# A change to a kernel

A Trainium2 kernel in raw Bass. Each change is traced through the code before it is run; then its result is given, and at the end why.

## The inputs

From the reference program:

~~~python
kernel_name = 'mk_conv_attn_hybrid_d2_conv_nhwc128_r4_65f8a1'
~~~

The reference program's inputs, by name, type and shape:

~~~text
x: float32 [8, 16, 16, 32]
L0_conv_w_in: float32 [32, 32]
L0_conv_b_in: float32 [32]
L0_conv_dw_w: float32 [3, 3, 1, 32]
L0_conv_dw_b: float32 [32]
L0_conv_ln_g: float32 [32]
L0_conv_ln_b: float32 [32]
L0_conv_w_off: float32 [32, 144]
L0_conv_b_off: float32 [144]
L0_conv_w_msk: float32 [32, 72]
L0_conv_b_msk: float32 [72]
L0_conv_w_out: float32 [32, 32]
L0_conv_b_out: float32 [32]
L1_ffn_router_w: float32 [32, 8]
L1_ffn_router_b: float32 [8]
L1_ffn_expert_w: float32 [8, 32, 32]
L1_ffn_expert_b: float32 [8, 32]
~~~

## The kernel

This version passes the check below. Parts that the changes do not touch are left out, as marked.

~~~python
from contextlib import ExitStack
import concourse.bass as bass
from concourse import mybir
F32 = mybir.dt.float32
I32 = mybir.dt.int32
ALU = mybir.AluOpType
ACT = mybir.ActivationFunctionType
AX = mybir.AxisListType.X
NI, H, W, C = 8, 16, 16, 32
P = NI * H
G, GC = 8, 4
K = 3
NP = K * K
NOFF, NMSK = 2 * NP * G, NP * G
NPROJ = NOFF + NMSK
PAD = 2 * NI
D = K
TW = 2 * K - 1
NX = 4
CHUNKS = tuple((x0, NX) for x0 in range(0, W, NX))
NCH = len(CHUNKS)
NJ = W * G
SLOTS = 3
PADY = K - 1
HP = H + 2 * PADY
VECTOR_PAIRS = ((0, 0), (1, 0), (0, 1), (0, 2), (1, 1), (1, 2))
POOL_PAIRS = ((2, 0), (2, 1), (2, 2))
PAIRS_OF_ROW = (((0, 0),), ((1, 0), (0, 1)), ((0, 2), (2, 0), (1, 1)), ((2, 1), (1, 2)), ((2, 2),))
PIECES = (((0, 2), (2, 5)), ((0, 5),), ((0, 5),), ((0, 5),), ((0, 2), (2, 4), (4, 5)))
HALVES = 2
GA = 2
GI = NI // GA
GT = GI * HALVES
NT = NI * HALVES
NE = 8
GN_EPS, CONV_EPS, LN_EPS = 1e-5, 1e-6, 1e-5
SCORE_BOUND = float(C)
LOG_EXP = "natural_log_exp_and_others"
OUT_OF_RACE = -1e30
WARM = {"start": 5, "group sums": 5, "squares": 4, "normalised": 1, "hats": 22, "layer norm": 5,
        "projection weights": 1}
def bcast(ap, dim, n):
    shape = list(ap.shape)
    return ap.unsqueeze(dim).to_broadcast(shape[:dim] + [n] + shape[dim:])
def hybrid_block(nc, a, out):
    with ExitStack() as ctx:
        def sb(name, shape, dt=F32):
            return ctx.enter_context(nc.sbuf_tensor(name, shape, dt))
        def sem(name):
            return ctx.enter_context(nc.semaphore(name))
# ... lines 51 to 64 left out
        ident = wide_ident[:, PAD:PAD + P]
        same_channel = sb("same_channel", [P, C])
        chan_mean = sb("chan_mean", [P, 4, C])
        quad_mask = sb("quad_mask", [P, 4])
# ... lines 69 to 131 left out
        image_all = sb("image_all", [P, H, W * C])
        image_flat = image_all[:, :, :].rearrange("p y j -> p (y j)")
        taps = image_flat[:, 0:SLOTS * TW * GC * P].rearrange("p (k t c j) -> p k t c j", k=SLOTS, t=TW, c=GC)
        tok = sb("tok", [P, NT, C])
        tok_s = sb("tok_s", [P, NT])
        tok_c = sb("tok_c", [P, NT, C])
        tok_q = sb("tok_q", [P, NT, C])
        tok_v = sb("tok_v", [P, NT])
        tok_d = sb("tok_d", [P, NT])
        tok_r = sb("tok_r", [P, NT])
        lnT = sb("lnT", [P, GA, HALVES, P])
        x_ctok = sb("x_ctok", [P, NT, C])
        w_mean = sb("w_mean", [P, 4])
        w_out_c = sb("w_out_c", [P, 4, C])
        same_quad = sb("same_quad", [P, 4, C])
        probs = image_all[:, 0:H // 2, :].rearrange("p y j -> p (y j)").rearrange(
            "p (n h s) -> p n h s", n=NI, h=HALVES)
        att_d = sb("att_d", [P, NT])
        att_r = sb("att_r", [P, NT])
        late = prod[:, :, :, :, :].rearrange("p a b k j -> p (a b k j)")
        def late_part(i):
            return late[:, i * NT * C:(i + 1) * NT * C]
        sqT = late_part(1).rearrange("p (a t) -> p a t", a=GA)
        rT = late_part(7).rearrange("p (a t) -> p a t", a=GA)
        tok2 = late_part(0).rearrange("p (t c) -> p t c", c=C)
        attT = late_part(5).rearrange("p (a t) -> p a t", a=GA)
        att = late_part(6).rearrange("p (t c) -> p t c", c=C)
        ln2T = late_part(2).rearrange("p (a h t) -> p a h t", a=GA, h=HALVES)
        logit = sb("logit", [P, NT, NE])
        lsame = sb("lsame", [P, NT, NE])
        first = sb("first", [P, NT, NE])
        second = sb("second", [P, NT, NE])
        l_rest = sb("l_rest", [P, NT, NE])
# ... lines 165 to 172 left out
        ps = ctx.enter_context(nc.psum_tensor("ps", [P, 8, 512], F32))
        image_dram = nc.dram_tensor("image_dram", [P, W * C], F32).ap()
# ... lines 175 to 181 left out
        (xT_done, vec_T, ln_T, x_mean, x_var, conv_done, x_proj_done, conv_T, proj_done, coef_done, image_T, flag_sum,
         taps_used, samp_T, conv_out, tokT_done, varT_done, ln_back, scores_done, pv_done, att_done, ln2T_done, logits_done,
         gateT_done, experts_done, residual_done, bias_done) = (
            sem(n) for n in ("xT_done", "vec_T", "ln_T", "x_mean", "x_var", "conv_done", "x_proj_done", "conv_T",
                             "proj_done", "coef_done", "image_T", "flag_sum", "taps_used", "samp_T", "conv_out",
                             "tokT_done", "varT_done", "ln_back", "scores_done", "pv_done", "att_done", "ln2T_done", "logits_done", "gateT_done",
                             "experts_done", "residual_done", "bias_done"))
        (tap_cols_ready, vec_cols_ready, ln_cols_ready, gn_rstd_ready, conv_squared, conv_rstd_ready, x_proj_ready, lower_ready, gT_ready, probs_ready, abs_ready,
         my_ready, over_ready, sampT_ready, sqT_ready, rT_ready, exp_done, attT_ready, ln2T_ready,
         tok2_squared, tok2_rstd_ready, gap_exp, gateT_ready, act_gated, result_ready) = (
            sem(n) for n in ("tap_cols_ready", "vec_cols_ready", "ln_cols_ready", "gn_rstd_ready", "conv_squared", "conv_rstd_ready", "x_proj_ready", "lower_ready",
                             "gT_ready", "probs_ready", "abs_ready", "my_ready", "over_ready", "sampT_ready",
                             "sqT_ready", "rT_ready", "exp_done", "attT_ready", "ln2T_ready",
                             "tok2_squared", "tok2_rstd_ready", "gap_exp", "gateT_ready", "act_gated", "result_ready"))
        (centring_ready, chan_mean_ready, x_summed, x_segments, x_normed, conv_summed, conv_normed,
         logits_read, upper_ready, last_hats, first_my, rden_ready, vector_weighted, image_ready, flag_ready, taps_ready, far_done, w_out_c_ready, samp_ready, sampT_copied, tok_ready, tok_centred, lnT_ready, att_ready,
         tok2_centred, tok2_summed, logits_kept, gap_ready, chosen, rtotal_ready, gate_s_ready, gated_ready, vector_summed, last_result_ready) = (
            sem(n) for n in ("centring_ready", "chan_mean_ready", "x_summed", "x_segments", "x_normed",
                             "conv_summed", "conv_normed", "logits_read", "upper_ready", "last_hats", "first_my", "rden_ready", "vector_weighted", "image_ready",
                             "flag_ready", "taps_ready", "far_done", "w_out_c_ready", "samp_ready", "sampT_copied", "tok_ready", "tok_centred",
                             "lnT_ready", "att_ready", "tok2_centred", "tok2_summed", "logits_kept", "gap_ready",
                             "chosen", "rtotal_ready", "gate_s_ready", "gated_ready", "vector_summed", "last_result_ready"))
        block = ctx.enter_context(nc.Block())
        def pbank(b, n=512, at=0):
            return ps[:, b, at:at + n]
        proj_ps = ps[:, :, :].rearrange("p b (t j) -> p (b t) j", t=2)
        CHUNK_SLOT = (12, 8, 4, 0)
        ACT_LOWER = (2, 3)
        COEF = (0, 2)
        MY = (4, 5)
        SAMPLED, SPARE = 6, 7
        SAMP_T = (7, 1, 2, 3)
        TOK_T, VAR_T = (5, 0), (4, 1)
        CONV_OUT, PV = 2, 6
        SCORE = (4, 5, 6, 7, 0, 1, 2, 3)
        LN_BACK = 4
        EXPERT = (5, 3, 4, 1, 0, 3, 4, 2)
        EXPERT_ORDER = (0, 1, 2, 3, 4, 7, 5, 6)
        GATE_T = 5
        ACT_GATED = (3, 7)
        VECTOR_GATED = (0, 1, 2, 4, 5, 6)
        POOL_SUMS = ((0, 0, 2), (1, 0, 2))
        def pixels_of(ty):
            lo, hi = max(0, K - 1 - ty), min(H, H + K - 1 - ty)
            return lo, hi
        def columns_of(ch):
            x0, nx = CHUNKS[ch]
            return slice(x0 * G, (x0 + nx) * G)
        def offsets_of(ch):
            slot = CHUNK_SLOT[ch]
            return proj_ps[:, slot:slot + NX, 0:NOFF].rearrange("p x (s g) -> p x s g", g=G)
        def hats_of(ch, d):
            return hat[:, :, d, columns_of(ch)].rearrange("p s (x g) -> p x s g", g=G)
        def my_bank(i):
            return pbank(MY[i % 2], K * NJ).rearrange("p (k j) -> p k j", k=K)
        def y_weights(engine, ky, dy, dst):
            return engine.tensor_tensor(dst, prob[:, ky:NP:K, :], hat[:, NP + ky:2 * NP:K, dy, :], ALU.mult)
        def x_weights(engine, ky, dy, rows):
            return engine.tensor_tensor(prod[:, ky, dy].rearrange("p (k d) j -> p k d j", d=D), bcast(rows, 2, D),
                                        hat[:, ky:NP:K, :, :], ALU.mult)
        def coef_rows(ty, t0, t1):
            b = COEF[ty % len(COEF)]
            return ps[:, b:b + 2, :].rearrange("p b j -> p (b j)")[:, t0 * P:t1 * P]
        def pieces_ready(ty, piece):
            return sum(len(p) for p in PIECES[:ty]) + piece + 1
        sampled = pbank(SAMPLED, GC * NJ).rearrange("p (c j) -> p j c", c=GC)
        def tokens_of(t, ga, side):
            return t.rearrange("n y (b s h) c -> s (y b) n (h c)", s=2, h=HALVES)[side, :, ga * GI:(ga + 1) * GI, :]
        def on_chip(buf, ga, side):
            return buf[64 * side:64 * side + 64, ga, :, :, :].rearrange("p n h c -> p n (h c)")
        def gated_by_channel(ga, q0, q1):
            return gated[:, ga, q0:q1, :, :, :].rearrange("p q h e c -> p (q h) (e c)").rearrange("p t (c e) -> p t c e", e=NE)
        @block.sync
        def _(sp):
# ... lines 256 to 275 left out
            sp.dma_start(router_b_all[:, :], a["router_b"].unsqueeze(0).to_broadcast([P, NE])).then_inc(late_in, 16)
            sp.wait_ge(image_ready, 1)
            for tx in (0, 1, 3, 4):
                lo, hi = max(0, G * (K - 1 - tx)), min(P, P + G * (K - 1 - tx))
                shift = G * (tx - (K - 1))
                sp.dma_start(images[lo:hi, tx, :, :, :], images[lo + shift:hi + shift, K - 1, :, :, :]).then_inc(img_in, 16)
            sp.wait_ge(flag_ready, 1)
            far = sp.value_load(flag[0:1, 0:1], min_val=0, max_val=1)
            with sp.If(far > 0):
# ... lines 285 to 295 left out
            sp.dma_start(tokens_of(out, 1, 0), on_chip(result, 1, 0)).then_inc(stored, 16)
            sp.wait_ge(stored, GA * 2 * 16)
        @block.gpsimd
        def _(g):
            count = [0]
            def then(ins):
                count[0] += 1
                ins.then_inc(pool_step, 1)
                g.wait_ge(pool_step, count[0])
            def where(view, pattern, base, mult, op, fill):
                return g.affine_select(out=view, in_=view, compare_op=op, fill=fill, base=base,
                                       pattern=pattern, channel_multiplier=mult)
# ... lines 308 to 339 left out
                ins = g.tensor_scalar(proj_w[:, q, NOFF:NPROJ].rearrange("p (s g) -> p s g", g=G),
                                      proj_raw[:, NOFF:NPROJ].rearrange("p (g s) -> p s g", g=G),
                                      proj_mask[:, q:q + 1], None, ALU.mult)
            ins.then_inc(proj_w_ready, 1)
            g.memset(images[:, K - 1, :, 0:PADY, :], 0.0)
            then(g.memset(images[:, K - 1, :, PADY + H:HP, :], 0.0))
            then(g.memset(images[0:32, 0:2, :, :, :], 0.0))
            then(g.memset(images[96:128, 3:5, :, :, :], 0.0))
            for ty in range(K - 1):
                ins = g.memset(taps[:, ty, :, :, 0:NI * pixels_of(ty)[0]], 0.0)
            ins.then_inc(edges_ready, 1)
            g.wait_ge(edges_ready, 1)
            g.wait_ge(tok_in, 5 * 16)
            xt = x_tok[:, :, :, :, :].rearrange("p a n h c -> p (a n h) c")
            g.tensor_tensor(xt, xt, bcast(b_out_all[:, :], 1, NT), ALU.add).then_inc(x_tok_ready, 1)
            g.tensor_scalar(same_quad[:, :, :], bcast(quad_mask[:, :], 2, C), 1.0, None, ALU.mult).then_inc(late_ready, 1)
            g.wait_ge(late_in, 8 * 16)
            g.tensor_tensor(w_out_bd[:, :, :], bcast(w_out4[:, :], 1, 4), bcast(quad_mask[:, :], 2, C),
                            ALU.mult).then_inc(late_ready, 1)
            g.tensor_tensor(router_bd[:, :, :], bcast(router4[:, :], 1, 4), bcast(quad_mask[:, :], 2, NE),
                            ALU.mult).then_inc(late_ready, 1)
            then(g.memset(tile_mask[:, :], 1.0))
            then(where(tile_mask[:, :], [[-NE, GT]], 0, 1, ALU.is_ge, 0.0))
            then(where(tile_mask[:, :], [[NE, GT]], NE - 1, -1, ALU.is_ge, 0.0))
            g.tensor_tensor(expert_b_bd[:, :, :], bcast(expert_b8[:, :], 1, GT),
                            bcast(tile_mask[:, :], 2, C), ALU.mult).then_inc(late_ready, 1)
            g.iota(priority[:, :], [[-1, NE]], base=NE, channel_multiplier=0,
                   allow_small_or_imprecise_dtypes=True)
            g.iota(coord_x[:, :].rearrange("p (i j x) -> p i j x", i=K, j=K),
                   [[1, K], [0, K], [1, W]], base=-1, channel_multiplier=0,
                   allow_small_or_imprecise_dtypes=True)
# ... lines 371 to 373 left out
            g.iota(pixel_no[:, :], [[1, W]], base=0, channel_multiplier=0,
                   allow_small_or_imprecise_dtypes=True).then_inc(late_ready, 1)
            for ch in range(NCH - 1):
                j = columns_of(ch)
                g.wait_ge(abs_ready, ch + 1)
                g.tensor_scalar(hat[:, :, 1, j], absoff[:, :, j], -1.0, 1.0, ALU.mult, ALU.add).then_inc(middle_ready, 1)
                if ch not in ACT_LOWER:
                    g.wait_ge(upper_ready, ch + 1)
                    g.tensor_tensor(hat[:, :, 0, j], absoff[:, :, j], hat[:, :, 2, j], ALU.subtract).then_inc(pool_lower_ready, 1)
            g.wait_ge(probs_ready, NCH)
            g.wait_ge(lower_ready, len(ACT_LOWER))
            g.wait_ge(pool_lower_ready, NCH - len(ACT_LOWER))
            g.wait_ge(upper_ready, NCH)
            def rows_for_vector(*numbers):
                for i in numbers:
                    y_weights(g, *VECTOR_PAIRS[i], my[:, VECTOR_PAIRS[i][0], VECTOR_PAIRS[i][1]]).then_inc(my_made, 1)
            def own_pair(i):
                ky, dy = POOL_PAIRS[i]
                then(y_weights(g, ky, dy, my[:, ky, dy]))
                x_weights(g, ky, dy, my[:, ky, dy]).then_inc(pool_weighted, 1)
            g.wait_ge(first_my, 1)
            rows_for_vector(1)
            g.wait_ge(last_hats, 1)
            g.wait_ge(middle_ready, NCH - 1)
            rows_for_vector(2, 3, 4)
# ... lines 399 to 416 left out
            for ga in range(GA):
                t = slice(ga * GT, (ga + 1) * GT)
                g.wait_ge(tok_centred, ga + 1)
                g.tensor_scalar(tok[:, t, :], tok[:, t, :], -1.0, None, ALU.add).then_inc(tok_less_ready, 1)
            for ga in range(GA):
                t = slice(ga * GT, (ga + 1) * GT)
                g.wait_ge(att_ready, ga + 1)
                g.wait_ge(tok_less_ready, ga + 1)
                g.tensor_tensor(tok2[:, t, :], att[:, t, :], tok[:, t, :], ALU.add).then_inc(tok2_ready, 1)
            g.wait_ge(rtotal_ready, 1)
            g.wait_ge(chosen, 1)
# ... lines 428 to 436 left out
        def _(pe):
            def keep_warm(bank, n):
                for _ in range(n):
                    pe.matmul(pbank(bank, P), ident, ident, start=True, stop=True)
# ... lines 441 to 447 left out
            pe.transpose(pbank(1, NP + 1), vec_rows[:, :, :].rearrange("r q c -> r (q c)"),
                         ident[0:NP + 1, 0:NP + 1]).then_inc(vec_T, 1)
            keep_warm(7, WARM["group sums"])
            def over_segments(at, even, odd):
                mean = chan_mean[:, :, :].rearrange("p q c -> p (q c)")
                pe.matmul(pbank(0, NI, at), mean, even, start=True, stop=False)
                return pe.matmul(pbank(0, NI, at), mean, odd, start=False, stop=True)
# ... lines 455 to 476 left out
            pe.wait_ge(ln_in, 2 * 16)
            pe.transpose(pbank(5, 2), ln_rows[:, :, :].rearrange("r q c -> r (q c)"), ident[0:2, 0:2]).then_inc(ln_T, 1)
            pe.wait_ge(ones_ready, 1)
            pe.wait_ge(w_in_ready, 1)
# ... lines 481 to 495 left out
            for ch, (x0, nx) in enumerate(CHUNKS):
                pe.wait_ge(gT_ready, (1, 2, 2, 3)[ch])
                if ch == 2:
                    pe.wait_ge(image_ready, 1)
                for i in range(nx):
                    x = x0 + i
# ... lines 502 to 504 left out
            def add_weights(ty):
                if ty >= len(COEF):
                    pe.wait_ge(taps_ready, pieces_ready(ty - len(COEF), len(PIECES[ty - len(COEF)]) - 1))
                first = [True, True]
                for ky, dy in PAIRS_OF_ROW[ty]:
                    if (ky, dy) in VECTOR_PAIRS:
                        pe.wait_ge(vector_weighted, VECTOR_PAIRS.index((ky, dy)) + 1)
                    else:
                        pe.wait_ge(pool_weighted, POOL_PAIRS.index((ky, dy)) + 1)
# ... lines 514 to 521 left out
            def add_taps(ty):
                for piece, (t0, t1) in enumerate(PIECES[ty]):
                    pe.wait_ge(taps_ready, pieces_ready(ty, piece))
                    for tx in range(t0, t1):
                        for c in range(GC):
                            last = NI * pixels_of(ty)[1]
                            ins = pe.matmul(ps[0:last, SAMPLED, c * NJ:(c + 1) * NJ], taps[:, ty % SLOTS, tx, c, 0:last], ident,
                                            start=(ty == 0 and tx == 0 and c == 0),
                                            stop=(ty == TW - 1 and tx == TW - 1), is_transpose=True,
                                            skip_group_check=True)
                ins.then_inc(taps_used, 1)
            pe.wait_ge(upper_ready, 1)
            pe.wait_ge(abs_ready, 1)
            for c in range(GC):
# ... lines 536 to 543 left out
            pe.wait_ge(x_proj_ready, 1)
            pe.matmul(ps[0:1, SPARE, 0:1], over_all[:, :], ones[:, 0:1], start=True, stop=True).then_inc(flag_sum, 1)
            add_taps(1)
            add_weights(3)
# ... lines 548 to 551 left out
            def centred_input(ga):
                for h in range(HALVES):
                    i = ga * GT + h * GI
                    pe.matmul(pbank(TOK_T[ga], P, h * P), x_ctok[:, i:i + GI, :], ident,
                              start=(h == 0), stop=False, skip_group_check=True)
            def tokens_channels_first(ga):
                for h in range(HALVES):
                    for side in range(2):
                        for q in range(GI):
                            ins = pe.matmul(pbank(TOK_T[ga], 64, h * P + side * 64)[q * C:(q + 1) * C, :],
                                            w_out_c[:, 2 * side + h, :], sampT[:, ga * GI + q, :, :], start=False,
                                            stop=(h == HALVES - 1 and side == 1), skip_group_check=True)
                ins.then_inc(tokT_done, 1)
            def variance(ga):
                pe.wait_ge(late_ready, 1)
                pe.wait_ge(sqT_ready, ga + 1)
                pe.matmul(pbank(VAR_T[ga], HALVES * P), same_quad[:, :, :], sqT[:, ga, :], start=True, stop=True).then_inc(varT_done, 1)
            pe.wait_ge(x_proj_ready, 1)
            pe.wait_ge(x_ctok_ready, GA)
            centred_input(0)
            for b in range(4):
                pe.wait_ge(samp_ready, b + 1)
                pe.transpose(pbank(SAMP_T[b], P), samp[:, b * 4 * G:(b + 1) * 4 * G, :].rearrange("p j c -> p (j c)"),
                             ident).then_inc(samp_T, 1)
            centred_input(1)
            pe.wait_ge(w_out_c_ready, 1)
            pe.wait_ge(sampT_ready, 2)
            pe.wait_ge(sampT_copied, 2)
            tokens_channels_first(0)
            tokens_channels_first(1)
            variance(0)
            variance(1)
            def tokens_first(ga):
                for side in range(2):
                    out_ps = ps[64 * side:64 * side + 64, CONV_OUT + ga, 0:GT * C].rearrange("p (h n c) -> p h n c", h=HALVES, n=GI)
                    for n in range(GI):
                        ins = pe.matmul(out_ps[:, :, n, :], sampT[:, ga * GI + n, :, :],
                                        w_out_bd[:, 2 * side:2 * side + 2, :], start=True, stop=True)
                ins.then_inc(conv_out, 1)
            def channels_first(bank, src, ga):
                for h in range(HALVES):
                    i = ga * GT + h * GI
                    t = pe.transpose(pbank(bank, P, h * P), src[:, i:i + GI, :], ident)
                return t
            def scores(ga):
                pe.wait_ge(lnT_ready, ga + 1)
                for q in range(GI):
                    if SCORE[ga * GI + q] >= CONV_OUT and ga == 1:
                        pe.wait_ge(tok_ready, SCORE[ga * GI + q] - CONV_OUT + 1)
                    for h in range(HALVES):
                        ins = pe.matmul(pbank(SCORE[ga * GI + q], 2 * P, h * 2 * P), lnT[q * C:(q + 1) * C, ga, h, :],
                                        lnT[q * C:(q + 1) * C, ga, :, :], start=True, stop=True)
                    if q % 2 == 1:
                        ins.then_inc(scores_done, 1)
            def values_back():
                pe.wait_ge(exp_done, 1)
                for ga in range(GA):
                    for h in range(HALVES):
                        ins = pe.transpose(pbank(LN_BACK, P, (ga * HALVES + h) * P), lnT[:, ga, h, :], ident)
                ins.then_inc(ln_back, 1)
            def weighted(ga):
                pe.wait_ge(exp_done, 2 + ga)
                pe.wait_ge(values_ready, ga + 1)
                for h in range(HALVES):
                    for q in range(GI):
                        ins = pe.matmul(ps[q * C:(q + 1) * C, PV + ga, 0:HALVES * P], tok_q[:, ga * GT + h * GI + q, :],
                                        probs[:, ga * GI + q, h, :], start=(h == 0), stop=(h == HALVES - 1))
                ins.then_inc(pv_done, 1)
            def att_to_tokens(ga):
                pe.wait_ge(attT_ready, ga + 1)
                for h in range(HALVES):
                    ins = pe.transpose(pbank(PV + ga, P, (HALVES + h) * P), attT[:, ga, h * P:(h + 1) * P], ident)
                ins.then_inc(att_done, 1)
            def router(ga):
                pe.wait_ge(ln2T_ready, ga + 1)
                for h in range(HALVES):
                    ins = pe.matmul(pbank(PV + ga, GI * NE, h * GI * NE), ln2T[:, ga, h, :], router_bd[:, :, :],
                                    start=True, stop=True)
                ins.then_inc(logits_done, 1)
            def residual(ga):
                pe.wait_ge(tok2_ready, ga + 1)
                pe.wait_ge(logits_kept, ga + 1)
                pe.matmul(pbank(PV + ga, GT * C), ident, tok2[:, ga * GT:(ga + 1) * GT, :], start=True, stop=False,
                          skip_group_check=True)
            def turn_gates():
                pe.wait_ge(gate_ready, 1)
                pe.wait_ge(gated_ready, 1)
                for ga in range(GA):
                    ins = pe.transpose(ps[0:GT * NE, GATE_T, ga * P:(ga + 1) * P], gate[:, ga * GT:(ga + 1) * GT, :], ident)
                ins.then_inc(gateT_done, 1)
            def chosen_bias(ga):
                pe.wait_ge(gateT_ready, 1)
                return pe.matmul(pbank(PV + ga, GT * C), gateT[:, ga, :], expert_b_bd[:, :, :], start=False, stop=(ga == 1),
                                 skip_group_check=True)
            def total(ga, q0, q1):
                return pbank(PV + ga, GT * C).rearrange("p (h q c) -> p h q c", h=HALVES, q=GI)[:, :, q0:q1, :]
            def experts(n):
                ga, q = n // GI, n % GI
                if n in (5, 6):
                    pe.wait_ge(gated_ready, n - 3)
                for h in range(HALVES):
                    ins = pe.matmul(pbank(EXPERT[n], NE * C, h * NE * C), ln2T[q * C:(q + 1) * C, ga, h, :],
                                    expert4[q * C:(q + 1) * C, :, :], start=True, stop=True)
                ins.then_inc(experts_done, 1)
            for ga in range(GA):
                tokens_first(ga)
                scores(ga)
            values_back()
            weighted(0)
            att_to_tokens(0)
            weighted(1)
            pe.wait_ge(tok2_centred, 1)
            channels_first(2, tok_c, 0).then_inc(ln2T_done, 1)
            att_to_tokens(1)
            pe.wait_ge(late_ready, 5)
            router(0)
            pe.wait_ge(tok2_centred, 2)
            channels_first(2, tok_c, 1).then_inc(ln2T_done, 1)
            router(1)
            for n in EXPERT_ORDER[:6]:
                experts(n)
            residual(0)
            residual(1)
            turn_gates()
            experts(5)
            experts(6)
            chosen_bias(0)
            pe.wait_ge(pair_summed, 1)
            pe.wait_ge(vector_summed, 2)
            pe.matmul(total(0, 0, GI), ident, moe[:, 0].rearrange("p q h c -> p h q c"), start=False, stop=True,
                      skip_group_check=True).then_inc(residual_done, 1)
            chosen_bias(1).then_inc(bias_done, 1)
        @block.scalar
        def _(act):
            count = [0]
            def then(ins):
                count[0] += 1
                ins.then_inc(act_step, 1)
                act.wait_ge(act_step, count[0])
            def inv_sqrt(dst, log, src, epsilon, scale):
                then(act.activation(log, src, ACT.Ln, bias=epsilon, scale=scale))
                return act.activation(dst, log, ACT.Exp, scale=-0.5)
# ... lines 694 to 719 left out
            for lo, hi, n in ((0, 2, 96), (2, 5, 96), (5, 6, 32)):
                act.wait_ge(conv_T, 1 if lo == 0 else 2)
                at = (lo if lo == 0 else lo - 2) * P
                act.activation(gT[0:n, lo:hi, :].rearrange("p t j -> p (t j)"),
# ... lines 724 to 727 left out
            def exponentials(ch):
                act.wait_ge(logits_read, ch + 1)
                act.activation(prob[:, :, columns_of(ch)], prob[:, :, columns_of(ch)], ACT.Exp).then_inc(probs_ready, 1)
            def magnitudes(ch):
                act.activation(absoff[:, :, columns_of(ch)].rearrange("p s (x g) -> p x s g", g=G), offsets_of(ch),
                               ACT.Abs).then_inc(abs_ready, 1)
            def lower_hats(ch):
                act.activation(hats_of(ch, 0), offsets_of(ch), ACT.Relu, scale=-1.0).then_inc(lower_ready, 1)
            exponentials(0)
            act.wait_ge(upper_ready, 1)
            for ch in range(NCH):
                if ch == NCH - 1:
# ... lines 740 to 743 left out
                if ch + 1 < NCH:
                    exponentials(ch + 1)
                    act.wait_ge(upper_ready, ch + 2)
            def keep_rows(i):
                ky, dy = VECTOR_PAIRS[i]
                act.wait_ge(my_made, i)
                if i >= 2:
                    act.wait_ge(vector_weighted, i - 1)
                act.activation(my_bank(i), my[:, ky, dy], ACT.Copy).then_inc(my_ready, 1)
            for i in range(1, 5):
# ... lines 754 to 757 left out
            act.wait_ge(middle_ready, NCH - 1)
            act.wait_ge(last_hats, 1)
            act.activation(absoff[:, :, :], absoff[:, :, :], ACT.Relu,
                           bias=minus_one[:, :], accum_out=over_all[:, :]).then_inc(over_ready, 1)
# ... lines 762 to 766 left out
            def squares_channels_first(ga):
                act.wait_ge(tokT_done, ga + 1)
                act.activation(sqT[:, ga, :], pbank(TOK_T[ga], HALVES * P), ACT.Square).then_inc(sqT_ready, 1)
            def deviation_channels_first(ga):
                act.wait_ge(varT_done, ga + 1)
                inv_sqrt(rT[:, ga, :], rT[:, ga, :], pbank(VAR_T[ga], HALVES * P), eps[:, 0:1], 1.0 / C).then_inc(rT_ready, 1)
            def squares(ga, centred, squared):
                g = slice(ga * GT, (ga + 1) * GT)
                act.wait_ge(centred, ga + 1)
                act.activation(tok_q[:, g, :], tok_c[:, g, :], ACT.Square).then_inc(squared, 1)
            def deviation(ga, summed, times, ready):
                g = slice(ga * GT, (ga + 1) * GT)
                act.wait_ge(summed, times)
                inv_sqrt(tok_r[:, g], tok_d[:, g], tok_v[:, g], eps[:, 0:1], 1.0 / C).then_inc(ready, 1)
            def exp_scores(n0, n1):
                act.wait_ge(scores_done, n1 // 2)
                b = SCORE[n0]
                act.activation(probs[:, n0:n1, :, :].rearrange("p n h s -> p (n h s)"),
                               ps[:, b:b + n1 - n0, :].rearrange("p b j -> p (b j)"), ACT.Exp, bias=neg_bound[:, :]).then_inc(exp_done, 1)
            def keep_attT():
                act.wait_ge(pv_done, GA)
                act.activation(attT[:, 1, :], pbank(PV + 1, HALVES * P), ACT.Copy).then_inc(attT_ready, 1)
            def keep_ln2T(ga):
                act.wait_ge(ln2T_done, ga + 1)
                act.activation(ln2T[:, ga, :, :].rearrange("p h t -> p (h t)"), pbank(2, 2 * P), ACT.Copy
                               ).then_inc(ln2T_ready, 1)
            def gate_experts(n, h):
                ga, q = n // GI, n % GI
                act.wait_ge(experts_done, EXPERT_ORDER.index(n) + 1)
                for e in range(NE):
                    ins = act.activation(gated_by_channel(ga, q, q + 1)[:, h, :, e], pbank(EXPERT[n], C, (h * NE + e) * C), ACT.Copy,
                                         scale=gate_s[:, ga * GT + h * GI + q, e:e + 1])
                return ins
            def keep_gateT():
                act.wait_ge(gateT_done, 1)
                act.activation(gateT[:, :, :].rearrange("p a j -> p (a j)"), ps[0:GT * NE, GATE_T, 0:GA * P], ACT.Copy
                               ).then_inc(gateT_ready, 1)
# ... lines 804 to 816 left out
            deviation(1, tok2_summed, 2, tok2_rstd_ready)
            act.wait_ge(gap_ready, 1)
            act.activation(top[:, 2, :], top[:, 1, :], ACT.Exp).then_inc(gap_exp, 1)
            act.wait_ge(gate_s_ready, 1)
# ... lines 821 to 834 left out
        def _(v):
            count = [0]
            def then(ins):
                count[0] += 1
                ins.then_inc(step, 1)
                v.wait_ge(step, count[0])
# ... lines 841 to 863 left out
            v.wait_ge(conv_squared, 1)
            v.tensor_reduce(c_sum[:, :], c_sq[:, :].rearrange("p (x c) -> p x c", c=C), AX, ALU.add).then_inc(conv_summed, 1)
            v.wait_ge(conv_rstd_ready, 1)
            v.tensor_tensor(c_norm[:, :].rearrange("p (x c) -> p x c", c=C),
# ... lines 868 to 872 left out
            v.tensor_tensor(image, pbank(3).rearrange("p (c j) -> p c j", c=GC), bcast(b_in_cols[:, :], 2, P),
                            ALU.add).then_inc(image_ready, 1)
            def mask_logits(ch):
                slot = CHUNK_SLOT[ch]
                v.wait_ge(proj_done, ch + 1)
                logits = proj_ps[:, slot:slot + NX, NOFF:NPROJ]
                lm = l_max[:, columns_of(ch)].rearrange("p (x g) -> p x g", g=G)
                then(v.tensor_reduce(lm, logits.rearrange("p x (s g) -> p x g s", g=G), AX, ALU.max))
                v.tensor_tensor(prob[:, :, columns_of(ch)].rearrange("p s (x g) -> p x s g", g=G),
                                logits.rearrange("p x (s g) -> p x s g", g=G), bcast(lm, 2, NP),
                                ALU.subtract).then_inc(logits_read, 1)
            def upper_hats(ch):
                v.tensor_scalar(hats_of(ch, 2), offsets_of(ch), 0.0, None, ALU.max).then_inc(upper_ready, 1)
            def products(ty):
                v.wait_ge(coef_done, ty + 1)
                if ty >= SLOTS:
                    v.wait_ge(taps_used, ty - SLOTS + 1)
                y0, y1 = pixels_of(ty)
                for t0, t1 in PIECES[ty]:
                    v.tensor_tensor(taps[:, ty % SLOTS, t0:t1, :, y0 * NI:y1 * NI],
                                    bcast(coef_rows(ty, t0, t1).rearrange("p (t j) -> p t j", j=P)[:, :, y0 * NI:y1 * NI], 2, GC),
                                    images[:, t0:t1, :, ty + y0:ty + y1, :].rearrange("p t c y n -> p t c (y n)"),
                                    ALU.mult).then_inc(taps_ready, 1)
            def weights(i):
                if i > 0:
                    v.wait_ge(my_ready, i)
                x_weights(v, *VECTOR_PAIRS[i], my_bank(i)).then_inc(vector_weighted, 1)
            for ch in range(NCH):
                mask_logits(ch)
                upper_hats(ch)
            v.wait_ge(upper_ready, NCH)
            v.wait_ge(probs_ready, NCH)
            v.wait_ge(lower_ready, len(ACT_LOWER))
            v.wait_ge(pool_lower_ready, NCH - len(ACT_LOWER))
            y_weights(v, *VECTOR_PAIRS[0], my_bank(0)).then_inc(first_my, 1)
            j = columns_of(NCH - 1)
            v.wait_ge(abs_ready, NCH)
            v.tensor_scalar(hat[:, :, 1, j], absoff[:, :, j], -1.0, 1.0, ALU.mult, ALU.add).then_inc(last_hats, 1)
            v.wait_ge(first_my, 1)
            v.wait_ge(last_hats, 1)
            v.wait_ge(middle_ready, NCH - 1)
            weights(0)
# ... lines 915 to 923 left out
            v.wait_ge(flag_sum, 1)
            v.tensor_scalar(flag[:, :], ps[0:1, SPARE, 0:1], 0.0, None, ALU.is_gt).then_inc(flag_ready, 1)
            products(3)
            v.wait_ge(flag_ready, 1)
            far = v.value_load(flag[0:1, 0:1], min_val=0, max_val=1)
            products(4)
            v.wait_ge(den_ready, 1)
            v.reciprocal(rden[:, :], den[:, :]).then_inc(rden_ready, 1)
            v.wait_ge(late_ready, 2)
            then(v.tensor_reduce(w_mean[:, :], w_out_bd[:, :, :], AX, ALU.add))
            v.scalar_tensor_tensor(out=w_out_c[:, :, :], in0=bcast(w_mean[:, :], 2, C), scalar=-1.0 / C, in1=w_out_bd[:, :, :],
                                   op0=ALU.mult, op1=ALU.add).then_inc(w_out_c_ready, 1)
            with v.If(far > 0):
                v.wait_ge(img_spread, NI * 16)
# ... lines 938 to 952 left out
                def nearness(coords, number):
                    v.tensor_scalar(gen_d, coords[:, :, :], number, 1.0, ALU.subtract, ALU.add)
                    v.drain()
                    v.tensor_scalar(gen_q, gen_d, -1.0, 2.0, ALU.mult, ALU.add)
                    v.drain()
                    v.tensor_tensor(gen_d, gen_d, gen_q, ALU.min)
                    v.drain()
# ... lines 960 to 979 left out
                v.drain()
            v.drain().then_inc(far_done, 1)
            v.wait_ge(taps_used, TW)
            v.wait_ge(far_done, 1)
            v.wait_ge(rden_ready, 1)
            for b in range(4):
                j = slice(b * NJ // 4, (b + 1) * NJ // 4)
                v.tensor_tensor(samp[:, j, :], sampled[:, j, :], bcast(rden[:, j], 2, GC), ALU.mult).then_inc(samp_ready, 1)
            for b in (1, 3):
                v.wait_ge(samp_T, b + 1)
                v.tensor_copy(sampT[:, :, :, b].rearrange("p n y -> p y n"),
                              pbank(SAMP_T[b], P).rearrange("p (y n) -> p y n", n=NI)).then_inc(sampT_copied, 1)
            def group(ga):
                return slice(ga * GT, (ga + 1) * GT)
            def centre(ga, src, centred):
                g = group(ga)
                then(v.tensor_reduce(tok_s[:, g], src[:, g, :], AX, ALU.add))
                v.scalar_tensor_tensor(out=tok_c[:, g, :], in0=bcast(tok_s[:, g], 2, C), scalar=-1.0 / C,
                                       in1=src[:, g, :], op0=ALU.mult, op1=ALU.add).then_inc(centred, 1)
            def sum_squares(ga, squared):
                v.wait_ge(squared, ga + 1)
                return v.tensor_reduce(tok_v[:, group(ga)], tok_q[:, group(ga), :], AX, ALU.add)
            def tokens(ga):
                v.wait_ge(conv_out, ga + 1)
                v.tensor_tensor(tok[:, group(ga), :].rearrange("p (h n) c -> p h n c", h=HALVES),
                                     pbank(CONV_OUT + ga, GT * C).rearrange("p (h n c) -> p h n c", h=HALVES, n=GI),
                                x_tok[:, ga, :, :, :].rearrange("p n h c -> p h n c"), ALU.add).then_inc(tok_ready, 1)
            def normalise(ga):
                v.wait_ge(rT_ready, ga + 1)
                v.tensor_tensor(lnT[:, ga, :, :].rearrange("p h t -> p (h t)"), pbank(TOK_T[ga], HALVES * P), rT[:, ga, :],
                                ALU.mult).then_inc(lnT_ready, 1)
            def values(ga):
                v.wait_ge(ln_back, 1)
                v.tensor_scalar(tok_q[:, group(ga), :].rearrange("p t c -> p (t c)"), pbank(LN_BACK, GT * C, ga * GT * C), 1.0, None,
                                ALU.add).then_inc(values_ready, 1)
            v.wait_ge(x_tok_ready, 1)
            for ga in range(GA):
                normalise(ga)
                tokens(ga)
            values(0)
            values(1)
            for ga in range(GA):
                v.wait_ge(tok_ready, ga + 1)
                centre(ga, tok, tok_centred)
            def attended(ga):
                g = group(ga)
                v.wait_ge(att_done, ga + 1)
                o = pbank(PV + ga, GT * C, HALVES * P).rearrange("p (t c) -> p t c", c=C)
                then(v.tensor_reduce(att_d[:, g], o, AX, ALU.add))
                then(v.reciprocal(att_r[:, g], att_d[:, g]))
                v.scalar_tensor_tensor(out=att[:, g, :], in0=o, scalar=float(C), in1=bcast(att_r[:, g], 2, C),
                                       op0=ALU.mult, op1=ALU.mult).then_inc(att_ready, 1)
                v.wait_ge(att_ready, ga + 1)
                v.scalar_tensor_tensor(out=tok_c[:, g, :], in0=att[:, g, :], scalar=-1.0, in1=tok_c[:, g, :],
                                       op0=ALU.add, op1=ALU.add).then_inc(tok2_centred, 1)
            def logits(ga):
                g = group(ga)
                v.wait_ge(logits_done, ga + 1)
                v.wait_ge(tok2_rstd_ready, ga + 1)
                v.tensor_tensor(logit[:, g, :], pbank(PV + ga, GT * NE).rearrange("p (t e) -> p t e", e=NE),
                                bcast(tok_r[:, g], 2, NE), ALU.mult).then_inc(logits_kept, 1)
                v.wait_ge(logits_kept, ga + 1)
                then(v.tensor_tensor(logit[:, g, :], logit[:, g, :], bcast(router_b_all[:, :], 1, GT), ALU.add))
            def choose():
                best, gap, e, total, rtotal, mark, scaled = (top[:, i, :] for i in range(7))
                marks = lsame[:, :, :]
                then(v.tensor_reduce(best, logit[:, :, :], AX, ALU.max))
# ... lines 1047 to 1051 left out
                then(v.scalar_tensor_tensor(out=l_rest[:, :, :], in0=first[:, :, :], scalar=OUT_OF_RACE,
                                            in1=l_rest[:, :, :], op0=ALU.mult, op1=ALU.add))
                v.tensor_reduce(gap, l_rest[:, :, :], AX, ALU.max).then_inc(gap_ready, 1)
                v.wait_ge(gap_ready, 1)
                then(v.tensor_tensor(marks, l_rest[:, :, :], bcast(gap, 2, NE), ALU.is_equal))
                then(v.tensor_tensor(marks, marks, bcast(priority[:, :], 1, NT), ALU.mult))
                v.tensor_reduce(mark, marks, AX, ALU.max)
                v.wait_ge(gap_exp, 1)
                then(v.tensor_scalar(total, e, 1.0, None, ALU.add))
                v.reciprocal(rtotal, total).then_inc(rtotal_ready, 1)
                then(v.tensor_tensor(second[:, :, :], marks, bcast(mark, 2, NE), ALU.is_equal))
                v.wait_ge(rtotal_ready, 1)
                v.tensor_tensor(scaled, rtotal, tok_r[:, :], ALU.mult)
                then(v.tensor_tensor(second[:, :, :], second[:, :, :], bcast(e, 2, NE), ALU.mult))
                v.tensor_tensor(second[:, :, :], first[:, :, :], second[:, :, :], ALU.add).then_inc(chosen, 1)
                v.wait_ge(chosen, 1)
                v.tensor_tensor(gate_s[:, :, :], second[:, :, :], bcast(scaled, 2, NE), ALU.mult).then_inc(gate_s_ready, 1)
                v.wait_ge(gate_s_ready, 1)
            def gated_experts(n):
                ga, q = n // GI, n % GI
                by_image = gate_s[:, group(ga), :].rearrange("p (h q) e -> p q h e", h=HALVES)
                v.wait_ge(experts_done, EXPERT_ORDER.index(n) + 1)
                v.tensor_tensor(gated[:, ga, q, :, :, :], pbank(EXPERT[n]).rearrange("p (h e c) -> p h e c", h=HALVES, e=NE),
                                bcast(by_image[:, q, :, :], 3, C), ALU.mult).then_inc(gated_ready, 1)
            v.wait_ge(pv_done, 1)
            v.tensor_copy(attT[:, 0, :], pbank(PV, HALVES * P)).then_inc(attT_ready, 1)
            attended(0)
            sum_squares(0, tok2_squared).then_inc(tok2_summed, 1)
            attended(1)
            v.wait_ge(late_ready, 5)
            logits(0)
            sum_squares(1, tok2_squared).then_inc(tok2_summed, 1)
            logits(1)
            choose()
            def sum_experts(n):
                ga, q = n // GI, n % GI
                by_channel = gated[:, ga, q, :, :, :].rearrange("p h e c -> p h c e")
                if n in ACT_GATED:
                    v.wait_ge(act_gated, ACT_GATED.index(n) + 1)
                    by_channel = gated_by_channel(ga, q, q + 1)
                else:
                    v.wait_ge(gated_ready, VECTOR_GATED.index(n) + 1)
                v.tensor_reduce(moe[:, ga, q, :, :], by_channel, AX, ALU.add).then_inc(vector_summed, 1)
            gated_experts(0)
            gated_experts(1)
# ... lines 1097 to 1110 left out
_ARGS = {"x": "x", "L0_conv_w_in": "w_in", "L0_conv_b_in": "b_in", "L0_conv_dw_w": "dw_w",
# ... lines 1112 to 1115 left out
def kernel(**inputs):
# ... lines 1117 to 1121 left out
    for name, short in _ARGS.items():
        arr = np.ascontiguousarray(inputs[name])
        arrays[f"in_{short}"] = arr
        aps[short] = nc.dram_tensor(f"in_{short}", arr.shape, F32, kind="ExternalInput").ap()
    out = nc.dram_tensor("out_dram", (NI, H, W, C), F32, kind="ExternalOutput").ap()
# ... lines 1127 to 1129 left out
~~~

## The check

Each version is built for the chip and then run in the instruction-level simulator with its race detector on. The run must end, and the outputs must be finite and agree with the reference within bounds. A version can fail by a data race, a semaphore race, a deadlock, NaN or inf, wrong values, a read of memory that it has not written, or a refusal by the build. The simulator fills memory that was never written with NaN and refuses most reads of bytes that still belong to an earlier tile. The race detector takes semaphore waits and drains, with what follows from them, as order. Queue order serves between TensorE's matmuls and transposes, except in the row-tile case below; on another engine it does not order a compute instruction's write after an earlier compute instruction's read, whatever the distance. It also counts as data races, when nothing orders them, two engines on one PSUM bank and 32-partition quadrant, reads included; two matmuls from different row tiles of one tiling mode into one bank and quadrant; and two Pool instructions in which different Q7 cores both read or both write the same 16 partitions, the cores being counted from each operand's start partition. A wait on an engine's compute instruction covers its earlier compute instructions. Most reads of SBUF or PSUM bytes last written under another tensor's name are refused, padding included.

## Change 1, to the kernel above

~~~diff
--- before.py
+++ after.py
@@ -144,9 +144,9 @@
         w_mean = sb("w_mean", [P, 4])
         w_out_c = sb("w_out_c", [P, 4, C])
         same_quad = sb("same_quad", [P, 4, C])
+        ident_sums = sb("ident_sums", [P, P + GI])
         probs = image_all[:, 0:H // 2, :].rearrange("p y j -> p (y j)").rearrange(
             "p (n h s) -> p n h s", n=NI, h=HALVES)
-        att_d = sb("att_d", [P, NT])
         att_r = sb("att_r", [P, NT])
         late = prod[:, :, :, :, :].rearrange("p a b k j -> p (a b k j)")
         def late_part(i):
@@ -194,12 +194,12 @@
                              "sqT_ready", "rT_ready", "exp_done", "attT_ready", "ln2T_ready",
                              "tok2_squared", "tok2_rstd_ready", "gap_exp", "gateT_ready", "act_gated", "result_ready"))
         (centring_ready, chan_mean_ready, x_summed, x_segments, x_normed, conv_summed, conv_normed,
-         logits_read, upper_ready, last_hats, first_my, rden_ready, vector_weighted, image_ready, flag_ready, taps_ready, far_done, w_out_c_ready, samp_ready, sampT_copied, tok_ready, tok_centred, lnT_ready, att_ready,
+         logits_read, upper_ready, last_hats, first_my, rden_ready, vector_weighted, image_ready, flag_ready, taps_ready, far_done, w_out_c_ready, samp_ready, sampT_copied, tok_ready, tok_centred, lnT_ready, first_attT_ready, att_ready,
          tok2_centred, tok2_summed, logits_kept, gap_ready, chosen, rtotal_ready, gate_s_ready, gated_ready, vector_summed, last_result_ready) = (
             sem(n) for n in ("centring_ready", "chan_mean_ready", "x_summed", "x_segments", "x_normed",
                              "conv_summed", "conv_normed", "logits_read", "upper_ready", "last_hats", "first_my", "rden_ready", "vector_weighted", "image_ready",
                              "flag_ready", "taps_ready", "far_done", "w_out_c_ready", "samp_ready", "sampT_copied", "tok_ready", "tok_centred",
-                             "lnT_ready", "att_ready", "tok2_centred", "tok2_summed", "logits_kept", "gap_ready",
+                             "lnT_ready", "first_attT_ready", "att_ready", "tok2_centred", "tok2_summed", "logits_kept", "gap_ready",
                              "chosen", "rtotal_ready", "gate_s_ready", "gated_ready", "vector_summed", "last_result_ready"))
         block = ctx.enter_context(nc.Block())
         def pbank(b, n=512, at=0):
@@ -214,7 +214,8 @@
         TOK_T, VAR_T = (5, 0), (4, 1)
         CONV_OUT, PV = 2, 6
         SCORE = (4, 5, 6, 7, 0, 1, 2, 3)
-        LN_BACK = 4
+        ATT_OUT = (0, 1)
+        LN_BACK = (4, 5)
         EXPERT = (5, 3, 4, 1, 0, 3, 4, 2)
         EXPERT_ORDER = (0, 1, 2, 3, 4, 7, 5, 6)
         GATE_T = 5
@@ -352,6 +353,8 @@
             g.wait_ge(tok_in, 5 * 16)
             xt = x_tok[:, :, :, :, :].rearrange("p a n h c -> p (a n h) c")
             g.tensor_tensor(xt, xt, bcast(b_out_all[:, :], 1, NT), ALU.add).then_inc(x_tok_ready, 1)
+            g.tensor_scalar(ident_sums[:, 0:P], ident, 1.0, None, ALU.mult)
+            g.tensor_scalar(ident_sums[:, P:P + GI], quad_mask[:, :], 1.0, None, ALU.mult)
             g.tensor_scalar(same_quad[:, :, :], bcast(quad_mask[:, :], 2, C), 1.0, None, ALU.mult).then_inc(late_ready, 1)
             g.wait_ge(late_in, 8 * 16)
             g.tensor_tensor(w_out_bd[:, :, :], bcast(w_out4[:, :], 1, 4), bcast(quad_mask[:, :], 2, C),
@@ -607,8 +610,8 @@
                 pe.wait_ge(exp_done, 1)
                 for ga in range(GA):
                     for h in range(HALVES):
-                        ins = pe.transpose(pbank(LN_BACK, P, (ga * HALVES + h) * P), lnT[:, ga, h, :], ident)
-                ins.then_inc(ln_back, 1)
+                        ins = pe.transpose(pbank(LN_BACK[ga], P, h * P), lnT[:, ga, h, :], ident)
+                    ins.then_inc(ln_back, 1)
             def weighted(ga):
                 pe.wait_ge(exp_done, 2 + ga)
                 pe.wait_ge(values_ready, ga + 1)
@@ -618,9 +621,10 @@
                                         probs[:, ga * GI + q, h, :], start=(h == 0), stop=(h == HALVES - 1))
                 ins.then_inc(pv_done, 1)
             def att_to_tokens(ga):
-                pe.wait_ge(attT_ready, ga + 1)
+                pe.wait_ge(first_attT_ready if ga == 0 else attT_ready, 1)
                 for h in range(HALVES):
-                    ins = pe.transpose(pbank(PV + ga, P, (HALVES + h) * P), attT[:, ga, h * P:(h + 1) * P], ident)
+                    ins = pe.matmul(pbank(ATT_OUT[ga], P + GI, h * (P + GI)), attT[:, ga, h * P:(h + 1) * P], ident_sums[:, :],
+                                    start=True, stop=True)
                 ins.then_inc(att_done, 1)
             def router(ga):
                 pe.wait_ge(ln2T_ready, ga + 1)
@@ -653,16 +657,17 @@
                     ins = pe.matmul(pbank(EXPERT[n], NE * C, h * NE * C), ln2T[q * C:(q + 1) * C, ga, h, :],
                                     expert4[q * C:(q + 1) * C, :, :], start=True, stop=True)
                 ins.then_inc(experts_done, 1)
-            for ga in range(GA):
-                tokens_first(ga)
-                scores(ga)
+            tokens_first(0)
+            scores(0)
+            tokens_first(1)
+            scores(1)
             values_back()
             weighted(0)
+            weighted(1)
             att_to_tokens(0)
-            weighted(1)
+            att_to_tokens(1)
             pe.wait_ge(tok2_centred, 1)
             channels_first(2, tok_c, 0).then_inc(ln2T_done, 1)
-            att_to_tokens(1)
             pe.wait_ge(late_ready, 5)
             router(0)
             pe.wait_ge(tok2_centred, 2)
@@ -1009,26 +1014,29 @@
                 v.tensor_tensor(lnT[:, ga, :, :].rearrange("p h t -> p (h t)"), pbank(TOK_T[ga], HALVES * P), rT[:, ga, :],
                                 ALU.mult).then_inc(lnT_ready, 1)
             def values(ga):
-                v.wait_ge(ln_back, 1)
-                v.tensor_scalar(tok_q[:, group(ga), :].rearrange("p t c -> p (t c)"), pbank(LN_BACK, GT * C, ga * GT * C), 1.0, None,
+                v.wait_ge(ln_back, ga + 1)
+                v.tensor_scalar(tok_q[:, group(ga), :].rearrange("p t c -> p (t c)"), pbank(LN_BACK[ga], GT * C), 1.0, None,
                                 ALU.add).then_inc(values_ready, 1)
             v.wait_ge(x_tok_ready, 1)
-            for ga in range(GA):
-                normalise(ga)
-                tokens(ga)
+            normalise(0)
+            tokens(0)
+            normalise(1)
+            v.wait_ge(tok_ready, 1)
+            centre(0, tok, tok_centred)
+            tokens(1)
+            v.wait_ge(tok_ready, 2)
+            centre(1, tok, tok_centred)
             values(0)
             values(1)
-            for ga in range(GA):
-                v.wait_ge(tok_ready, ga + 1)
-                centre(ga, tok, tok_centred)
             def attended(ga):
                 g = group(ga)
                 v.wait_ge(att_done, ga + 1)
-                o = pbank(PV + ga, GT * C, HALVES * P).rearrange("p (t c) -> p t c", c=C)
-                then(v.tensor_reduce(att_d[:, g], o, AX, ALU.add))
-                then(v.reciprocal(att_r[:, g], att_d[:, g]))
-                v.scalar_tensor_tensor(out=att[:, g, :], in0=o, scalar=float(C), in1=bcast(att_r[:, g], 2, C),
-                                       op0=ALU.mult, op1=ALU.mult).then_inc(att_ready, 1)
+                o = pbank(ATT_OUT[ga], HALVES * (P + GI)).rearrange("p (h t) -> p h t", h=HALVES)
+                inverse = att_r[:, g].rearrange("p (h n) -> p h n", h=HALVES)
+                then(v.reciprocal(inverse, o[:, :, P:P + GI]))
+                v.scalar_tensor_tensor(out=att[:, g, :].rearrange("p (h n) c -> p h n c", h=HALVES),
+                                       in0=o[:, :, 0:P].rearrange("p h (n c) -> p h n c", n=GI), scalar=float(C),
+                                       in1=bcast(inverse, 3, C), op0=ALU.mult, op1=ALU.mult).then_inc(att_ready, 1)
                 v.wait_ge(att_ready, ga + 1)
                 v.scalar_tensor_tensor(out=tok_c[:, g, :], in0=att[:, g, :], scalar=-1.0, in1=tok_c[:, g, :],
                                        op0=ALU.add, op1=ALU.add).then_inc(tok2_centred, 1)
@@ -1074,7 +1082,7 @@
                 v.tensor_tensor(gated[:, ga, q, :, :, :], pbank(EXPERT[n]).rearrange("p (h e c) -> p h e c", h=HALVES, e=NE),
                                 bcast(by_image[:, q, :, :], 3, C), ALU.mult).then_inc(gated_ready, 1)
             v.wait_ge(pv_done, 1)
-            v.tensor_copy(attT[:, 0, :], pbank(PV, HALVES * P)).then_inc(attT_ready, 1)
+            v.tensor_copy(attT[:, 0, :], pbank(PV, HALVES * P)).then_inc(first_attT_ready, 1)
             attended(0)
             sum_squares(0, tok2_squared).then_inc(tok2_summed, 1)
             attended(1)
~~~

### Trace

1. The hunks, in order.
- Buffers: `ident_sums` [128, 132] added (528 B per partition), `att_d` (64 B) removed.
- Semaphores: `first_attT_ready` added.
- Banks: `ATT_OUT = (0, 1)` added; `LN_BACK` goes from 4 to (4, 5).
- Pool: two `tensor_scalar` writes fill `ident_sums` before `same_quad`.
- PE `values_back`: group ga goes to bank 4 or 5, with one `ln_back` increment each.
- PE `att_to_tokens`: a matmul against `ident_sums` into banks 0/1 replaces the transposes into banks 6/7; the waits change.
- PE order: both `weighted`, then both `att_to_tokens`, then `channels_first(2, tok_c, 0)`.
- Vector: both `centre` calls move before `values`; `values` waits for ga + 1; `attended` takes sums from PSUM, with 4-D views; `attT[:, 0]` signals `first_attT_ready`.

2. `ident_sums`: who fills it, and is the PE ordered after that? Columns 0:128 come from `ident`, columns 128:132 from `quad_mask[:, :]`, so all 132 are written under this name. Both writes precede the Pool instruction that gives `late_ready` its first printed increment. PE `variance(0)` does `pe.wait_ge(late_ready, 1)` long before `att_to_tokens(0)`, and a wait on a compute instruction covers its engine's earlier compute instructions. The Pool-side sources sit behind `g.wait_ge(edges_ready, 1)`, which covers earlier Pool work; the producers of `wide_ident` and `quad_mask` are left out, though the neighbouring `same_quad` reads `quad_mask` at the same point. The two new writes cover disjoint columns and start at partition 0, so each Q7 core keeps its own 16 partitions.

3. `values_back`, banks 4 and 5. Has everybody finished with bank 5 when h=0, ga=1 is written? Bank 5 held `TOK_T[0]`, then score image 1. `normalise(0)` read it before `lnT_ready` 1, on which `scores(0)` waits. `exp_scores` reads banks from `SCORE[n0]`; its calls are left out, but `scores_done` counts pairs, so the first `exp_done` covers at least images 0 and 1, banks 4 and 5, if calls run in image order. `pe.wait_ge(exp_done, 1)` stands before both. Increments: after ga=0 `ln_back`=1, after ga=1 it is 2; `values(0)` waits for 1 and reads bank 4, `values(1)` waits for 2 and reads bank 5. PE may write bank 5 while Vector reads bank 4: different banks. Each group fills 2*128 = 256 = GT*C columns, all of which are read.

4. Next users of 4 and 5: `experts(0)` in bank 5, `experts(2)` in bank 4. They follow `pe.wait_ge(tok2_centred, 2)`, and Vector signals that after `values(1)`. Ordered.

5. `ATT_OUT` banks 0 and 1. These held score images 4 and 5. Could ACT still be reading them? `att_to_tokens(0)` now follows `weighted(1)`, which waits `exp_done` 3. `weighted(1)` reads `probs` of images 4..7, so the third increment must cover all exponentials for the starting version's reads to be ordered. The reads of banks 0..3 are finished. Earlier readers (`normalise(1)` on bank 0, ACT on `VAR_T[1]` = 1) precede `lnT_ready` 2. Next writers are `experts(3)` in bank 1 and `experts(4)` in bank 0, again behind `tok2_centred` 2, so behind `attended(1)`. No collision.

6. Matmul shape: stationary `attT[:, ga, h*128:(h+1)*128]` is 128 by 128, moving is 128 by 132, outputs at columns 0:132 and 132:264, under 512. The second `start=True` clears bits for the bank, not the data, as the Trainium skill's PSUM page states; neither half accumulates later, so h=0 survives.

7. Values. Output column j<128 is the transposed attention; column 128+n sums rows of quadrant n, since `quad_mask` is the quadrant indicator that `same_quad` relies on. The old `att_d` summed the 32 channels of token t = h*4+n. `inverse` [p, h, n] maps to the same t in `att_r`. Scalar C is unchanged, so att is the same up to fp32 rounding.

8. `attT` signals. Before, Vector and ACT both raised `attT_ready`. With `weighted(1)` now ahead, ACT could copy group 1 before Vector copied group 0; does a wait mix them? `att_to_tokens(0)` waits `first_attT_ready` 1, from Vector only; `att_to_tokens(1)` waits `attT_ready` 1, from `keep_attT` only. Each condition has one possible increment. Vector reads bank 6 while PE writes bank 7 and ACT later reads 7: no shared bank.

9. Deadlock on PE order. `att_to_tokens(1)` needs `keep_attT`, which needs `pv_done` 2, already issued. Then `channels_first(..., 0)` needs `attended(0)`, which needs only `att_done` 1. A cycle would arise if ACT ran `keep_ln2T(0)` before `keep_attT`, for `ln2T_done` 1 now comes after `att_to_tokens(1)`. The ACT call order is left out. `squares(0)` ahead of `keep_attT` would be harmless. The old PE issued `weighted(1)` before waiting for `tok2_centred` 1, which makes an early `keep_attT` the natural place, but this is not proven.

10. Vector order. First trip: `normalise(0)`, `tokens(0)` raises `tok_ready` to 1, `normalise(1)`, wait 1, `centre(0)`. Then `tokens(1)` waits `conv_out` 2. PE issues `tokens_first(1)` right after `scores(0)`, which waits only for `lnT_ready` 1: progress. `scores(1)` waits `tok_ready` 1 and 2 for banks 2 and 3; `tokens(1)` supplies the second without needing scores. `values_back` follows, and Vector reaches `values(0)` after `centre(1)`. No cycle.

11. Early `centre(0)`: Pool may subtract 1 from `tok[:, 0:8]` while Vector writes `tok[:, 8:16]`; disjoint. The reads of `tok[:, 0:8]` end by `tok_centred` 1, on which Pool waits. Unchanged code in `attended` updates `tok_c` after a self-wait on `att_ready`, later than both centrings.

12. `tok_q`: ACT squares group ga after `tok2_centred` ga+1, which follows `att_done` ga+1 and so both PE `weighted` reads. `router(0)` writes bank 6 after Vector's copy; `router(1)` writes bank 7 after ACT's, through `attT_ready`.

13. Legality of the new Vector operands. Reciprocal reads [2, 4] from PSUM in fp32: fine. `scalar_tensor_tensor` gets [128, 2, 4, 32] views, one PSUM tensor and one SBUF tensor, within the limit of one PSUM input. Are three free dimensions encodable beside an immediate? The Trainium skill's DVE operand page says the three-3-D-pattern layout has no immediate, so this instruction may have shorter patterns. Strides: out is contiguous (one dim); in0 is 132, 32, 1, where 32*4 folds to [2, 128]; in1 is 4, 1, 0, where 4 and 1 fold to [8, 32]. Each needs at most two free dims when folded. Whether the builder folds them is not printed; the skill does not say what it refuses here.

14. Weighing. Bank reuse, signals and arithmetic all close on printed waits. What remains is the pattern rank in step 13 (a build refusal) and the unseen ACT order in step 9 (a deadlock), each possible rather than shown. The riskiest new access is the write of banks 0 and 1, closed by `pe.wait_ge(exp_done, 2 + ga)` in `weighted(1)`. The forecast is a pass.

Verdict before the run: it passes the check (chance of passing: 77 in 100).

### Result

The version passed the check. It also gave the right result on a Trainium2 chip.

## Why change 1 passed

A near version failed with a semaphore race:

~~~text
SemaphoreRace: Activation (I-862) increments semaphore 178:attT_ready from 1 to 2 and is not ordered after PE (I-711)'s wait for it >= 1, which can be met by DVE (I-1146) (incremented it to 1) and also by this update: on hardware the wait may pass after either.
~~~

From that version to this one:

~~~diff
--- before.py
+++ after.py
@@ -195,10 +195,10 @@
                              "tok2_squared", "tok2_rstd_ready", "gap_exp", "gateT_ready", "act_gated", "result_ready"))
         (centring_ready, chan_mean_ready, x_summed, x_segments, x_normed, conv_summed, conv_normed,
-         logits_read, upper_ready, last_hats, first_my, rden_ready, vector_weighted, image_ready, flag_ready, taps_ready, far_done, w_out_c_ready, samp_ready, sampT_copied, tok_ready, tok_centred, lnT_ready, att_ready,
+         logits_read, upper_ready, last_hats, first_my, rden_ready, vector_weighted, image_ready, flag_ready, taps_ready, far_done, w_out_c_ready, samp_ready, sampT_copied, tok_ready, tok_centred, lnT_ready, first_attT_ready, att_ready,
          tok2_centred, tok2_summed, logits_kept, gap_ready, chosen, rtotal_ready, gate_s_ready, gated_ready, vector_summed, last_result_ready) = (
             sem(n) for n in ("centring_ready", "chan_mean_ready", "x_summed", "x_segments", "x_normed",
                              "conv_summed", "conv_normed", "logits_read", "upper_ready", "last_hats", "first_my", "rden_ready", "vector_weighted", "image_ready",
                              "flag_ready", "taps_ready", "far_done", "w_out_c_ready", "samp_ready", "sampT_copied", "tok_ready", "tok_centred",
-                             "lnT_ready", "att_ready", "tok2_centred", "tok2_summed", "logits_kept", "gap_ready",
+                             "lnT_ready", "first_attT_ready", "att_ready", "tok2_centred", "tok2_summed", "logits_kept", "gap_ready",
                              "chosen", "rtotal_ready", "gate_s_ready", "gated_ready", "vector_summed", "last_result_ready"))
         block = ctx.enter_context(nc.Block())
@@ -622,5 +622,5 @@
                 ins.then_inc(pv_done, 1)
             def att_to_tokens(ga):
-                pe.wait_ge(attT_ready, ga + 1)
+                pe.wait_ge(first_attT_ready if ga == 0 else attT_ready, 1)
                 for h in range(HALVES):
                     ins = pe.matmul(pbank(ATT_OUT[ga], P + GI, h * (P + GI)), attT[:, ga, h * P:(h + 1) * P], ident_sums[:, :],
@@ -1083,5 +1083,5 @@
                                 bcast(by_image[:, q, :, :], 3, C), ALU.mult).then_inc(gated_ready, 1)
             v.wait_ge(pv_done, 1)
-            v.tensor_copy(attT[:, 0, :], pbank(PV, HALVES * P)).then_inc(attT_ready, 1)
+            v.tensor_copy(attT[:, 0, :], pbank(PV, HALVES * P)).then_inc(first_attT_ready, 1)
             attended(0)
             sum_squares(0, tok2_squared).then_inc(tok2_summed, 1)
~~~

The easiest place to break was the signalling of `attT`. The change puts `weighted(1)` before `att_to_tokens(0)`, so `pv_done` can reach 2 before the PE waits for the first half of `attT`. `keep_attT` on ScalarE waits only for `act.wait_ge(pv_done, GA)`; nothing orders it after VectorE's copy of `attT[:, 0, :]`.

In the near version both copies incremented `attT_ready`, and `att_to_tokens(0)` waited for it to reach 1. The message names that pair: DVE I-1146 raises it to 1, Activation I-862 raises it from 1 to 2, and PE I-711's wait can be met by either. On that path the PE could read `attT[:, 0]` before VectorE had written it. In the kernel before the change, `weighted(1)` followed `att_to_tokens(0)` on the PE, so `pv_done` could not be 2 until that wait had passed.

This version gives VectorE its own semaphore, `.then_inc(first_attT_ready, 1)`, and waits with `pe.wait_ge(first_attT_ready if ga == 0 else attT_ready, 1)`. Each wait has one possible increment. The deciding rule, that a wait must not be open to different unordered increments, comes from the message and the check.

The trace in hindsight. Step 8 decided it: it saw that ScalarE could copy group 1 first and closed the doubt with the one increment behind each wait. Step 9 rested on the left-out ScalarE call order, and the pass settles that no deadlock arises there. Step 13 left open whether the builder accepts the four-dimensional views in `scalar_tensor_tensor`; the build accepted them, and the chip run gave the right result. Steps 3 and 5 relied on left-out `exp_scores` calls, step 5 partly by arguing from the reads of the starting version; the pass supports both for the simulated program. Step 2 left the producers of `wide_ident` and `quad_mask` unseen, and the check found no fault there.

To carry over. When a reordering removes the step that kept two engines' increments of one semaphore apart, check whether the lower wait can now be met by the other engine's increment; a separate semaphore per producer closes it.
